# A change to a kernel

A Trainium2 kernel in Tile for eight cores. Each change is traced through the code before it is run; then its result is given, and at the end why.

## The inputs

From the reference program:

~~~python
kernel_name = 'mk_cond_seq_d2_seqx_r8_4e81e3'
~~~

The reference program's inputs, by name, type and shape, before any split over the cores:

~~~text
x: bfloat16 [2, 512, 144]
cond_1152: bfloat16 [2, 144]
L0_cond_w_adaln: bfloat16 [144, 864]
L0_cond_b_adaln: bfloat16 [864]
L0_cond_w_qkv: bfloat16 [144, 432]
L0_cond_b_qkv: bfloat16 [432]
L0_cond_w_proj: bfloat16 [144, 144]
L0_cond_b_proj: bfloat16 [144]
L0_cond_w_gate: bfloat16 [144, 4]
L0_cond_w1: bfloat16 [4, 144, 576]
L0_cond_b1: bfloat16 [4, 576]
L0_cond_w2: bfloat16 [4, 576, 144]
L0_cond_b2: bfloat16 [4, 144]
L1_cond_w_qkv: bfloat16 [144, 432]
L1_cond_b_qkv: bfloat16 [432]
L1_cond_w_proj: bfloat16 [144, 144]
L1_cond_b_proj: bfloat16 [144]
L1_cond_w_fc1: bfloat16 [144, 576]
L1_cond_b_fc1: bfloat16 [576]
L1_cond_w_fc2: bfloat16 [576, 144]
L1_cond_b_fc2: bfloat16 [144]
L1_cond_w_ada: bfloat16 [144, 864]
L1_cond_b_ada: bfloat16 [864]
~~~

## The kernel

This version passes the check below.

~~~python
import concourse.bass as bass
from concourse import mybir
from concourse.libnrt import (
    PhysicalAddress,
    get_dma_mask_from_physical,
    logical_to_physical_core_id,
)
from concourse.masks import make_identity
BF16 = mybir.dt.bfloat16
F16 = mybir.dt.float16
F32 = mybir.dt.float32
ALU = mybir.AluOpType
ACTF = mybir.ActivationFunctionType
AX = mybir.AxisListType
ENG = mybir.EngineType
C = 144
NTOK = 128
CA, CB = 128, 16
HC = C // 2
ROWS = (HC, HC + 1)
H, HD = 16, 9
PVH = 5
PA, PB = 14 * HD, 2 * HD
VW = H * (HD + 1)
E, HID = 4, 576
SCALE = float(HD) ** -0.5
EPS = 1e-6
EXP_SET = "natural_log_exp_and_others"
GELU_SET = "gelu_apprx_tanh_and_others"
def input_shard_spec():
    return {"x": ("core_a", None, None), "cond_1152": ("core_a", None)}
def _engines(src, dst, want, taken):
    free = get_dma_mask_from_physical(src, dst) & ~taken
    mine = [e for e in range(16) if free >> e & 1][:want]
    assert len(mine) == want
    return sum(1 << e for e in mine)
class _InOrder:
    def __init__(self, tc, eng):
        self._tc, self._eng = tc, eng
    def __getattr__(self, name):
        fn = getattr(self._eng, name)
        def call(*a, **k):
            ins = fn(*a, **k)
            self._tc.keep_in_program_order(ins)
            return ins
        return call
def kernel(tc, ins, outs):
    nc = tc.nc
    with (
        tc.tile_pool(name="sb", bufs=1) as sb,
        tc.tile_pool(name="wk", bufs=2) as wk,
        tc.tile_pool(name="pp", bufs=1, space=bass.MemoryType.PSUM) as pp,
    ):
        _Kernel(tc, nc, ins, outs[0], sb, wk, pp).run()
class _Kernel:
    def __init__(self, tc, nc, ins, out, sb, wk, pp):
        self.tc, self.nc, self.ins, self.out = tc, nc, ins, out
        self.sb, self.wk, self.pp = sb, wk, pp
        self.turn = {}
        self.V = _InOrder(tc, nc.vector)
        self.S = _InOrder(tc, nc.scalar)
        self.G = _InOrder(tc, nc.gpsimd)
        self.P = _InOrder(tc, nc.tensor)
    def T(self, name, shape, dt):
        return self.sb.tile(shape, dt, name=name, tag=name)
    BANKS = {"S": (0, 3), "M": (3, 1), "T": (4, 4)}
    def PS(self, tag, shape, dt, name):
        n = 1
        for d in shape[1:]:
            n *= d
        size = 2 if n * (2 if dt == F16 else 4) > 2048 else 1
        lo, num = self.BANKS[tag]
        at = -(-self.turn.get(tag, 0) // size) * size % num
        self.turn[tag] = at + size
        return self.pp.tile(shape, dt, tag=f"{tag}{at}_{size}_{name}", bufs=1, name=name, offset=(lo + at) * 2048)
    def mm2(self, dst, lhs, rhs):
        for c in range(2):
            self.P.matmul(dst, lhsT=lhs(c), rhs=rhs(c), start=c == 0, stop=c == 1)
    def mm2_first(self, tiles):
        for t in tiles:
            dst, lhs, rhs = t[0]
            self.P.matmul(dst, lhsT=lhs(0), rhs=rhs(0), start=True, stop=False)
        for t in tiles:
            dst, lhs, rhs = t[0]
            self.P.matmul(dst, lhsT=lhs(1), rhs=rhs(1), start=False, stop=True)
            for dst, lhs, rhs in t[1:]:
                self.mm2(dst, lhs, rhs)
    def warm(self, n):
        t = self.PS("S", [128, 512], F32, "warm")
        for _ in range(n):
            self.P.matmul(t[:], lhsT=self.zer[:, 0:128], rhs=self.zer[:], start=True, stop=True)
    def load_w(self, eng, t, w, b, cut=CA):
        eng.dma_start(out=t[0:cut, 0], in_=w[0:cut, :])
        eng.dma_start(out=t[0:C - cut, 1], in_=w[cut:C, :])
        if b is not None:
            eng.dma_start(out=t[C - cut:C - cut + 1, 1], in_=b[:].rearrange("(o n) -> o n", o=1))
    def load_ada(self, l, w, b):
        t = self.wada[l]
        self.nc.sync.dma_start(out=t[0:HC], in_=w[:, :].rearrange("(k p) n -> p k n", k=2))
        self.nc.sync.dma_start(out=t[HC:HC + 1, 1], in_=b[:].rearrange("(o n) -> o n", o=1))
    def transpose_z(self, z, zp, j):
        for c in range(2):
            self.P.transpose(out=zp[c][:, j * 128:(j + 1) * 128], in_=z[:, c * 128:(c + 1) * 128],
                             identity=self.ident[:])
    def modulation(self):
        mp = self.PS("T", [128, 4], F32, "modp")
        for i in range(4):
            lo = i // 2 * C + i % 2 * CA
            self.mm2(mp[:, i:i + 1], lambda c: self.wada[0][0:ROWS[c], c, lo:lo + 128],
                     lambda c: self.sc[0:ROWS[c], c:c + 1])
        for p in range(2):
            self.V.tensor_scalar(out=self.modT[:, 2 * p:2 * p + 2], in0=mp[:, 2 * p:2 * p + 2],
                                 scalar1=float(p), scalar2=None, op0=ALU.add)
    def scale_rows(self):
        sp = self.PS("S", [128, 3, C], F32, "scalep")
        for n, (l, p) in enumerate(((0, 4), (1, 1), (1, 4))):
            self.mm2(sp[:, n, :], lambda c: self.scb[0:ROWS[c], c, :],
                     lambda c: self.wada[l][0:ROWS[c], c, p * C:(p + 1) * C])
        return lambda: self.S.activation(self.srow[:], sp[:], ACTF.Identity, bias=self.one[:])
    def gate_rows(self, l, tag):
        self.gp = gp = self.PS(tag, [128, 2, C], F32, f"gatep{l}")
        for n, p in enumerate((2, 5)):
            self.mm2(gp[:, n, :], lambda c: self.scb[0:ROWS[c], c, :],
                     lambda c, p=p: self.wada[l][0:ROWS[c], c, p * C:(p + 1) * C])
    def gate_out(self, l):
        self.S.activation(self.gate[l][:], self.gp[:], ACTF.Copy)
    def fold_gate(self, pairs, gate):
        for d, s, (lo, hi) in pairs:
            shape = list(d.shape)
            gb = gate[lo:hi, :]
            for _ in range(len(shape) - 2):
                gb = gb.unsqueeze(1)
            self.G.tensor_tensor(out=d, in0=s, in1=gb.to_broadcast(shape), op=ALU.mult)
    def modulate(self, dst, zp):
        m = self.modT
        self.V.tensor_scalar(out=dst[0], in0=zp[0], scalar1=m[:, 2:3],
                             scalar2=m[:, 0:1], op0=ALU.mult, op1=ALU.add)
        self.S.activation(dst[1], zp[1], ACTF.Identity,
                          scale=m[0:CB, 3:4], bias=m[0:CB, 1:2])
    def rstd(self, rs, var):
        self.S.activation(rs, var, ACTF.Ln, bias=self.eps[:])
        self.S.activation(rs, rs, ACTF.Exp, scale=-0.5)
    def ln_apply(self, dst, src, mean, rs):
        self.V.tensor_scalar(out=dst, in0=src, scalar1=mean, scalar2=rs, op0=ALU.subtract, op1=ALU.mult)
    def ln_one(self, xt, l, shift, row, nm, dst, then_gelu):
        V = self.V
        st = self.wk.tile([128, 6], F32, name=f"st{nm}", tag="st1")
        mv = self.wk.tile([128, 2], F32, name=f"mv{nm}", tag="mv1")
        rs = self.wk.tile([128, 1], F32, name=f"rs{nm}", tag="rs1")
        V.bn_stats(st[:], xt)
        V.bn_aggr(mv[:], st[:])
        self.rstd(rs[:], mv[:, 1:2])
        if then_gelu:
            self.S.preload_act_table_set(GELU_SET)
        z = self.zpad[0]
        V.scalar_tensor_tensor(out=z[:, 0:C], in0=xt, scalar=mv[:, 0:1], in1=self.srow[:, row, :],
                               op0=ALU.subtract, op1=ALU.mult)
        dg = self.wk.tile([128, 128], F16, name=f"dg{nm}", tag="dg1")
        V.tensor_scalar(out=dg[:], in0=self.ident[:], scalar1=rs[:], scalar2=None, op0=ALU.mult)
        zp = [self.PS("S", [128, 128], F32, f"zp{nm}{c}") for c in range(2)]
        for c in range(2):
            lo = shift * C + c * CA
            for k in range(2):
                self.P.matmul(zp[c][:], lhsT=self.wada[l][0:ROWS[k], k, lo:lo + 128],
                              rhs=self.scb[0:ROWS[k], k, :], start=k == 0, stop=False)
        for c in range(2):
            self.P.matmul(zp[c][:], lhsT=z[:, c * 128:(c + 1) * 128], rhs=dg[:], start=False, stop=True)
        if then_gelu:
            self.warm(1)
        V.tensor_copy(out=dst[0], in_=zp[0][:])
        if then_gelu:
            V.tensor_copy(out=dst[1], in_=zp[1][0:CB, :])
        else:
            self.S.activation(dst[1], zp[1][0:CB, :], ACTF.Copy)
    def attention(self, l, rhs_q, rhs_k, lhs_v, late=lambda: None):
        P, V, S, G, PS = self.P, self.V, self.S, self.G, self.PS
        q4, qT, kT, vt, mpad, qA = self.q4, self.qT, self.kT, self.vt, self.mpad, self.qA
        tps, pts = {}, {}
        def wcols(w, c, g):
            return w[:, c, 4 * g:4 * g + 4, :].rearrange("p h d -> p (h d)")
        def mm_keys(dst, g, lo, hi):
            self.mm2(dst, lambda c: wcols(self.wkp, c, g), lambda c: rhs_k(c, lo, hi))
        def first_keys(lo, hi, on_act):
            kp = PS("S", [128, hi - lo], F32, f"kp{l}_0_{lo}")
            mm_keys(kp[:], 0, lo, hi)
            if on_act:
                S.activation(kT[:, 0, lo:hi], kp[:], ACTF.Copy)
            else:
                V.tensor_copy(out=kT[:, 0, lo:hi], in_=kp[:])
        def queries0():
            qp0 = PS("T", [128, 128], F32, f"qpa{l}")
            self.mm2(qp0[:], lambda c: wcols(self.wqp, c, 0), rhs_q)
            for i in (0, 2):
                V.tensor_tensor(out=q4[:, 0, i:i + 2], in0=qp0[:].unsqueeze(1).to_broadcast([128, 2, 128]),
                                in1=self.bmask[:, i:i + 2].unsqueeze(2).to_broadcast([128, 2, 128]), op=ALU.mult)
        def queries(tag):
            qp = PS(tag, [128, 3, 128], F32, f"qpb{l}")
            for g in range(1, 4):
                self.mm2(qp[:, g - 1, :], lambda c: wcols(self.wqp, c, g), rhs_q)
            S.activation(qT[:, 1:4, :], qp[:], ACTF.Copy)
            for i in range(4):
                r = slice(32 * i, 32 * i + 32)
                G.tensor_copy(out=q4[r, 1:4, i, :], in_=qT[r, 1:4, :])
        vp = None
        def values(js):
            for j in js:
                self.mm2(vp[:, j // 2, (j % 2) * VW:(j % 2 + 1) * VW], lambda c: lhs_v(c, j),
                         lambda c: self.wvp[:, c].rearrange("p h d -> p (h d)"))
        def values_out():
            S.activation(vt[:, :, 0:H, :].rearrange("p (a j) h d -> p a j (h d)", a=2),
                         vp[:, :, 0:2 * VW].rearrange("p a (j x) -> p a j x", j=2), ACTF.Copy)
        if l == 0:
            first_keys(0, 256, True)
            self.gate_rows(0, "T")
            queries0()
            first_keys(256, 512, True)
            queries("S")
            self.gate_out(0)
            vp = PS("T", [128, 2, 512], F32, f"vp{l}")
            values((0, 1))
            self.after_strips()
        else:
            queries0()
            queries("T")
            self.gate_rows(1, "M")
            self.gate_out(1)
            vp = PS("T", [128, 2, 512], F32, f"vp{l}")
            values((0,))
            first_keys(0, 128, True)
            k23 = PS("T", [128, 2, 512], F32, f"kp{l}_23")
            for g in (2, 3):
                mm_keys(k23[:, g - 2, 0:128], g, 0, 128)
            yield
            first_keys(128, 384, True)
            first_keys(384, 512, False)
            k1 = PS("S", [128, 512], F32, f"kp{l}_1")
            mm_keys(k1[:], 1, 0, 512)
            S.activation(kT[:, 1, :], k1[:], ACTF.Copy)
        om = None
        def score(u, k):
            g, i = u // 2, 2 * (u % 2) + k
            sp = PS("S", [128, 512], F32, f"s{l}_{u}_{k}")
            P.matmul(sp[:], lhsT=q4[:, g, i, :], rhs=kT[:, g, :], start=True, stop=True)
            V.tensor_reduce(out=mpad[:, u, 32 * i:32 * i + 1], in_=sp[:], axis=AX.X, op=ALU.max)
        def sub_max(u, qp=None):
            g, lo = u // 2, 64 * (u % 2)
            if qp is None:
                qp = om[:, 256:384] if u < 6 else PS("S", [128, 128], F32, f"qp{l}_{u}")
            if g == 0:
                for i in (lo // 32, lo // 32 + 1):
                    P.matmul(qp[:], lhsT=self.ident[:], rhs=q4[:, 0, i, :], start=i == lo // 32, stop=False)
            else:
                P.matmul(qp[:], lhsT=self.ident[:], rhs=qT[:, g, :], start=True, stop=False)
            P.matmul(qp[:], lhsT=mpad[:, u, :], rhs=self.ident[:], start=False, stop=True)
            if u < 7:
                S.activation(qA[lo:lo + 64, g, :], qp[lo:lo + 64, :], ACTF.Copy)
            else:
                V.tensor_copy(out=qA[lo:lo + 64, g, :], in_=qp[lo:lo + 64, :])
        def logits(u):
            g = u // 2
            tp = PS("T", [128, 2, 4, 128], F32, f"t{l}_{u}")
            for c in range(4):
                for k in range(2):
                    i = 2 * (u % 2) + k
                    r = slice(32 * i, 32 * i + 32)
                    P.matmul(tp[:, k, c, :], lhsT=kT[r, g, c * 128:(c + 1) * 128], rhs=qA[r, g, :],
                             start=True, stop=True)
            tps[u] = tp
        def exp(u, ks=(0, 1)):
            if u not in pts:
                pts[u] = self.wk.tile([128, 2, 4, 128], F16, name=f"p{l}_{u}", tag="pt", bufs=8)
            a, b = ks[0], ks[-1] + 1
            S.activation(pts[u][:, a:b], tps[u][:, a:b], ACTF.Exp, scale=SCALE)
        def pv(u):
            for k in range(2):
                h = 2 * u + k
                dst = opsum[:, h:h + PVH, :] if u < 7 else last[:, k:k + PVH, :]
                for c in range(4):
                    P.matmul(dst, lhsT=pts[u][:, k, c, :], rhs=vt[:, c, h:h + PVH, :], start=c == 0, stop=c == 3)
        score(0, 0)
        score(0, 1)
        if l == 0:
            k1 = PS("M", [128, 512], F32, f"kp{l}_1")
            mm_keys(k1[:], 1, 0, 512)
            S.activation(kT[:, 1, :], k1[:], ACTF.Copy)
            score(1, 0)
            values((2, 3))
            values_out()
            score(1, 1)
        else:
            values((1, 2, 3))
            values_out()
            score(1, 0)
            score(1, 1)
        if l == 0:
            k2 = PS("T", [128, 512], F32, f"kp{l}_2")
            mm_keys(k2[:], 2, 0, 512)
            qps = PS("T", [128, 2, 128], F32, "qp01")
            sub_max(0, qps[:, 0, :])
            S.activation(kT[:, 2, :], k2[:], ACTF.Copy)
            score(2, 0)
            score(2, 1)
            sub_max(1, qps[:, 1, :])
        else:
            om = PS("M", [128, 512], F32, f"om{l}")
            mm_keys(k23[:, 0, 128:], 2, 128, 512)
            sub_max(0)
            mm_keys(k23[:, 1, 128:], 3, 128, 512)
            S.activation(kT[:, 2:4, :], k23[:], ACTF.Copy)
            score(2, 0)
            score(2, 1)
        logits(0)
        for u in range(1, 8):
            if u == 1 and l == 0:
                exp(0)
                score(3, 0)
                k3 = PS("M", [128, 512], F32, f"kp{l}_3")
                mm_keys(k3[:], 3, 0, 512)
                S.activation(kT[:, 3, :], k3[:], ACTF.Copy)
                om = PS("M", [128, 512], F32, f"om{l}")
                score(3, 1)
                logits(1)
                continue
            sub_max(u)
            if u == 2:
                opsum = om[:, 0:(H + PVH - 1) * (HD + 1)].rearrange("p (h d) -> p h d", d=HD + 1)
            exp(u - 1)
            if u < 6:
                score(u + 2, 0)
                score(u + 2, 1)
            elif u == 6:
                pv(0)
            else:
                pv(1)
                pv(2)
            logits(u)
        exp(7, (0,))
        exp(7, (1,))
        for u in range(3, 7):
            pv(u)
        self.normalize(l, opsum, 0, 14)
        self.late_out = late()
        last = PS("S", [128, PVH + 1, HD + 1], F32, f"ol{l}")
        pv(7)
        self.normalize(l, last, 14, 16)
        self.warm(1)
        yield
    def normalize(self, l, src, lo, hi):
        n = hi - lo
        rcp = self.T(f"rcp{l}_{lo}", [128, n], F32)
        self.V.reciprocal(rcp[:], src[:, 0:n, HD])
        self.V.tensor_tensor(out=self.zpad[1][:, lo * HD:hi * HD].rearrange("p (h d) -> p h d", h=n),
                             in0=src[:, 0:n, 0:HD], in1=rcp[:].unsqueeze(2).to_broadcast([128, n, HD]),
                             op=ALU.mult)
    def attn_out(self, l, wp, after_proj, res_pe):
        V, S, P, PS = self.V, self.S, self.P, self.PS
        o = self.zpad[1]
        oa = PS("T", [128, 128], F16, f"oTa{l}")
        ob = PS("T", [128, 128], F16, f"oTb{l}")
        yp = PS("T", [128, C], F32, f"y{l}")
        P.transpose(out=oa[0:PA, :], in_=o[:, 0:PA], identity=self.ident[:])
        S.activation(self.oT[0:PA, 0, :], oa[0:PA, :], ACTF.Copy)
        for n, r in enumerate(res_pe):
            P.matmul(yp[:], lhsT=self.ident[:], rhs=r, start=n == 0, stop=False)
        P.transpose(out=ob[0:PB, :], in_=o[:, PA:C], identity=self.ident[:])
        V.tensor_copy(out=self.oT[0:PB, 1, :], in_=ob[0:PB, :])
        P.matmul(yp[:], lhsT=self.oT[0:PA, 0, :], rhs=wp[0:PA, 0, :], start=False, stop=False)
        P.matmul(yp[:], lhsT=self.oT[:, 1, :], rhs=wp[:, 1, :], start=False, stop=True)
        after_proj()
        return yp
    def run(self):
        tc, nc, ins, T, PS = self.tc, self.nc, self.ins, self.T, self.PS
        V, S, G, P = self.V, self.S, self.G, self.P
        sy = nc.sync
        S.preload_act_table_set(EXP_SET)
        pe_own = nc.tensor.partition_id() % 4
        xb = T("xb", [128, 4, C], BF16)
        sy.dma_start(out=xb[:], in_=ins["x"][0, :, :].rearrange("(p j) c -> p j c", j=4))
        self.eps = T("eps", [128, 1], F32)
        self.zer = T("zer", [128, 512], BF16)
        cond = T("cond", [HC, 2], BF16)
        V.memset(self.eps[:], EPS)
        cv = ins["cond_1152"][0, :]
        for k, eng in ((0, S), (1, G)):
            eng.dma_start(out=cond[:, k:k + 1], in_=cv[k * HC:(k + 1) * HC].rearrange("(p o) -> p o", o=1))
        self.wada = [T(f"wada{l}", [HC + 1, 2, 6 * C], BF16) for l in range(2)]
        V.memset(self.zer[:], 0.0)
        self.warm(5)
        self.load_ada(0, ins["L0_cond_w_adaln"], ins["L0_cond_b_adaln"])
        wqkv = [T(f"wqkv{l}", [128, 2, 3 * C], BF16) for l in range(2)]
        S.dma_start(out=wqkv[0][:, 0], in_=ins["L0_cond_w_qkv"][0:CA, :])
        G.dma_start(out=wqkv[0][0:CB, 1], in_=ins["L0_cond_w_qkv"][CA:C, :])
        G.dma_start(out=wqkv[0][CB:CB + 1, 1], in_=ins["L0_cond_b_qkv"][:].rearrange("(o n) -> o n", o=1))
        self.sc = sc = T("c_silu", [HC + 1, 2], F16)
        wqp = T("wqp", [128, 2, H, 32], F16)
        wkp = T("wkp", [128, 2, H, 32], F16)
        wvp = T("wvp", [128, 2, H, HD + 1], F16)
        hT0 = T("hT0", [128, 2, 512], F16)
        V.memset(wqp[:], 0.0)
        V.memset(wkp[:], 0.0)
        V.memset(wvp[:], 0.0)
        V.memset(hT0[:, 1, :], 0.0)
        V.memset(sc[:], 1.0)
        self.ident = T("ident", [128, 128], F16)
        G.memset(self.ident[:], 0.0)
        tc.keep_in_program_order(nc.gpsimd.affine_select(
            out=self.ident[:], in_=self.ident[:], pattern=[[-1, 128]], base=0, channel_multiplier=1,
            compare_op=ALU.not_equal, fill=1.0))
        G.memset(hT0[0:32, 1, :], 1.0)
        self.bmask = T("bmask", [128, 4], F16)
        G.memset(self.bmask[:], 0.0)
        for i in range(4):
            G.memset(self.bmask[32 * i:32 * i + 32, i:i + 1], 1.0)
        self.zpad = [T(f"zpad{i}", [128, 256], F16) for i in range(4)]
        for z in self.zpad:
            V.memset(z[:, C:256], 0.0)
        self.modT = T("modT", [128, 4], F32)
        self.srow = T("srow", [128, 3, C], F32)
        self.one = T("one", [128, 1], F32)
        G.memset(self.one[:], 1.0)
        self.gate = [T(f"gate{l}", [128, 2, C], F32) for l in range(2)]
        self.scb = T("c_bcast", [HC + 1, 2, 128], F16)
        def prep(l, dst, base, at):
            w = wqkv[l][:, :, base * C:(base + 1) * C].rearrange("p k (h d) -> p k h d", d=HD)
            G.tensor_copy(out=dst[:, 0, :, at:at + HD], in_=w[:, 0])
            G.tensor_copy(out=dst[0:CB + 1, 1, :, at:at + HD], in_=w[0:CB + 1, 1])
        one = T("brow", [32, 1], F32)
        G.memset(one[:], 1.0)
        tc.keep_in_program_order(nc.gpsimd.affine_select(
            out=one[:], in_=one[:], pattern=[[0, 1]], base=-CB, channel_multiplier=1,
            compare_op=ALU.is_equal, fill=0.0))
        G.tensor_scalar(out=wkp[0:32, 1, :, 0:1].rearrange("p h o -> p (h o)"),
                        in0=one[:].to_broadcast([32, H]), scalar1=-1.0, scalar2=None, op0=ALU.mult)
        G.tensor_copy(out=wvp[0:32, 1, :, HD:HD + 1].rearrange("p h o -> p (h o)"),
                      in_=one[:].to_broadcast([32, H]))
        st = T("st0", [128, 4, 6], F32)
        mv = T("mv0", [128, 4, 2], F32)
        rs = T("rs0", [128, 4], F32)
        ex = T("c_ex", [HC, 2], F32)
        S.activation(ex[:], cond[:], ACTF.Exp, scale=-1.0)
        V.bn_stats(st[:, 0, :], xb[:, 0, :])
        V.bn_stats(st[:, 1, :], xb[:, 1, :])
        V.bn_aggr(mv[:, 0, :], st[:, 0, :])
        V.tensor_scalar(out=ex[:], in0=ex[:], scalar1=1.0, scalar2=None, op0=ALU.add)
        V.bn_aggr(mv[:, 1, :], st[:, 1, :])
        self.rstd(rs[:, 0:2], mv[:, 0:2, 1])
        V.bn_stats(st[:, 2, :], xb[:, 2, :])
        V.reciprocal(ex[:], ex[:])
        V.bn_stats(st[:, 3, :], xb[:, 3, :])
        V.tensor_tensor(out=sc[0:HC, :], in0=cond[:], in1=ex[:], op=ALU.mult)
        V.bn_aggr(mv[:, 2, :], st[:, 2, :])
        V.bn_aggr(mv[:, 3, :], st[:, 3, :])
        self.rstd(rs[:, 2:4], mv[:, 2:4, 1])
        for j in range(2):
            self.ln_apply(self.zpad[j][:, 0:C], xb[:, j, :], mv[:, j, 0:1], rs[:, j:j + 1])
        self.modulation()
        for j in range(2, 4):
            self.ln_apply(self.zpad[j][:, 0:C], xb[:, j, :], mv[:, j, 0:1], rs[:, j:j + 1])
        prep(0, wqp, 0, 1)
        prep(0, wkp, 1, 1)
        G.tensor_copy(out=self.scb[:], in_=sc[:].unsqueeze(2).to_broadcast([HC + 1, 2, 128]))
        prep(0, wvp, 2, 0)
        self.mpad = T("mpad", [128, 8, 128], F16)
        G.memset(self.mpad[:].bitcast(F32), 0.0)
        self.q4 = T("q4", [128, 4, 4, 128], F16)
        G.memset(self.q4[:, 1:4].bitcast(F32), 0.0)
        zp = [[PS("S" if c else "T", [128, 256], F16, f"zp0_{i}{c}") for c in range(2)] for i in range(2)]
        for i in range(2):
            for j in range(2):
                self.transpose_z(self.zpad[2 * i + j], zp[i], j)
            cs = slice(i * 256, (i + 1) * 256)
            self.modulate((hT0[:, 0, cs], hT0[0:CB, 1, cs]), (zp[i][0][:], zp[i][1][0:CB, :]))
        self.turn["T"] += 1
        xown = T("xown", [128, C], BF16)
        pid = nc.sync.partition_id()
        sy.dma_start(out=xown[:],
                     in_=ins["x"][0, bass.ds((pid % 4) * 128, 128), :].rearrange("(p j) c -> j p c", j=4))
        wproj = [T(f"wproj{l}", [128, 2, C], BF16) for l in range(2)]
        self.load_w(sy, wproj[0], ins["L0_cond_w_proj"], ins["L0_cond_b_proj"], PA)
        wgate = T("wgate", [128, 2, E], BF16)
        w1 = T("w1", [128, 2, E, HID], BF16)
        w1d = ins["L0_cond_w1"]
        sy.dma_start(out=w1[:, 0], in_=w1d[:, 0:CA, :].rearrange("e c h -> c e h"))
        w2 = T("w2", [128, E, 5, C], BF16)
        w2d = ins["L0_cond_w2"]
        for e in range(E):
            sy.dma_start(out=w2[:, e, 0:4, :], in_=w2d[e, 0:512, :].rearrange("(k p) c -> p k c", p=128))
        sy.dma_start(out=w2[64:128, :, 4, :], in_=w2d[:, 512:576, :].rearrange("e p c -> p e c"))
        sy.dma_start(out=w2[0:1, :, 4, :], in_=ins["L0_cond_b2"][:, :].rearrange("(o e) c -> o e c", o=1))
        self.load_w(sy, wqkv[1], ins["L1_cond_w_qkv"], ins["L1_cond_b_qkv"])
        self.load_w(sy, wproj[1], ins["L1_cond_w_proj"], ins["L1_cond_b_proj"], PA)
        wf1 = T("wf1", [128, 2, HID], BF16)
        wf2 = T("wf2", [128, 5, C], BF16)
        wf2d = ins["L1_cond_w_fc2"]
        sy.dma_start(out=wf2[:, 0:4, :], in_=wf2d[0:512, :].rearrange("(k p) c -> p k c", p=128))
        sy.dma_start(out=wf2[64:128, 4, :], in_=wf2d[512:576, :])
        sy.dma_start(out=wf2[0:1, 4, :], in_=ins["L1_cond_b_fc2"][:].rearrange("(o c) -> o c", o=1))
        def late_loads():
            G.memset(wgate[:], 0.0)
            G.memset(w1[:, 1].bitcast(F32), 0.0)
            G.memset(wf1[:, 1].bitcast(F32), 0.0)
            self.load_w(sy, wgate, ins["L0_cond_w_gate"], None)
            sy.dma_start(out=w1[0:CB, 1], in_=w1d[:, CA:C, :].rearrange("e c h -> c e h"))
            sy.dma_start(out=w1[CB:CB + 1, 1], in_=ins["L0_cond_b1"][:, :].rearrange("(o e) h -> o e h", o=1))
            self.load_ada(1, ins["L1_cond_w_ada"], ins["L1_cond_b_ada"])
            self.load_w(sy, wf1, ins["L1_cond_w_fc1"], ins["L1_cond_b_fc1"])
        self.qT = T("qT", [128, 4, 128], F16)
        self.kT = T("kT", [128, 4, 512], F16)
        self.vt = T("vt", [128, 4, H + PVH - 1, HD + 1], F16)
        G.memset(self.vt[:, :, H:, :], 0.0)
        self.qA = T("qA", [128, 4, 128], F16)
        self.oT = T("oT", [128, 2, 128], F16)
        self.wqp, self.wkp, self.wvp = wqp, wkp, wvp
        own = hT0[:].rearrange("p c (j t) -> p c j t", j=4)
        at0 = self.attention(0, lambda c: own[:, c, :, bass.ds(pe_own * 32, 32)],
                             lambda c, lo, hi: hT0[:, c, lo:hi],
                             lambda c, j: hT0[:, c, j * 128:(j + 1) * 128],
                             late=self.scale_rows)
        self.after_strips = late_loads
        next(at0)
        G.memset(self.oT[:, 1, :], 0.0)
        G.memset(self.oT[0:32, 1, :], 1.0)
        wpf = [T(f"wpf{l}", [128, 2, C], F16) for l in range(2)]
        for l in range(2):
            G.memset(wpf[l][:, 1, :], 0.0)
        w2f = T("w2f", [128, E, 5, C], F16)
        G.memset(w2f[0:64, :, 4, :], 0.0)
        wf2f = T("wf2f", [128, 5, C], F16)
        G.memset(wf2f[0:64, 4, :], 0.0)
        hm = T("hm", [128, E, 5, 128], F16)
        hf_ = T("hf", [128, 5, 128], F16)
        G.memset(hm[0:64, :, 4, :], 0.0)
        G.memset(hm[0:1, :, 4, :], 1.0)
        G.memset(hf_[0:64, 4, :], 0.0)
        G.memset(hf_[0:1, 4, :], 1.0)
        hTm = T("hTm", [128, 2, 128], F16)
        G.memset(hTm[:, 1, :], 0.0)
        G.memset(hTm[0:32, 1, :], 1.0)
        hT1 = T("hT1", [128, 4, 2, 128], F16)
        G.memset(hT1[:, :, 1, :], 0.0)
        G.memset(hT1[0:32, :, 1, :], 1.0)
        oall = T("oall", [128, 2, 4, C], BF16)
        G.memset(oall[:], 0.0)
        def proj_pairs(l):
            return ((wpf[l][0:PA, 0, :], wproj[l][0:PA, 0, :], (0, PA)),
                    (wpf[l][0:PB + 1, 1, :], wproj[l][0:PB + 1, 1, :], (0, PB + 1)))
        self.fold_gate(proj_pairs(0), self.gate[0][:, 0, :])
        self.fold_gate([(w2f[:, e, 0:4, :], w2[:, e, 0:4, :], (0, 128)) for e in range(E)]
                       + [(w2f[lo:hi, :, 4, :], w2[lo:hi, :, 4, :], (lo, hi)) for lo, hi in ((64, 128), (0, 1))], self.gate[0][:, 1, :])
        prep(1, wqp, 0, 1)
        prep(1, wkp, 1, 1)
        prep(1, wvp, 2, 0)
        with tc.collective(replica_groups=[list(range(8))], shared_outs=[hT1[:], oall[:]], sems=3) as cc:
            self.rest(cc, xown, wpf, w1, w2f, wgate, wf1, wf2f, hm, hf_, hTm, hT1, oall, proj_pairs, wf2)
    def rest(self, cc, xown, wpf, w1, w2f, wgate, wf1, wf2f, hm, hf_, hTm, hT1, oall,
             proj_pairs, wf2):
        tc, nc, T, PS = self.tc, self.nc, self.T, self.PS
        V, S, G, P = self.V, self.S, self.G, self.P
        sem_h, sem_near, sem_far = cc.sems
        x1 = T("x1", [128, C], F32)
        def after_proj():
            self.late_out()
            self.warm(4)
        yp = self.attn_out(0, wpf[0], after_proj, (xown[:],))
        self.ln_one(yp[:], 0, 3, 0, "m", (hTm[:, 0, :], hTm[0:CB, 1, :]), True)
        def block(dst, w, lo):
            return dst, (lambda c: w[:, c, lo:lo + 128]), (lambda c: hTm[:, c, :])
        def hidden_tile(w, nm, k0=0, k1=4, tag="S"):
            p = PS(tag, [128, k1 - k0, 128], F32, f"h{nm}{k0}")
            return p, [block(p[:, k - k0, :], w, k * 128) for k in range(k0, k1)]
        def hidden(dst, w, nm, k0=0, k1=4, tag="S"):
            p, blocks = hidden_tile(w, nm, k0, k1, tag)
            for b in blocks:
                self.mm2(*b)
            gelu(dst[:, k0:k1, :], p[:])
        def gelu(dst, src):
            S.activation(dst, src, ACTF.Gelu_apprx_tanh)
        S.activation(x1[:], yp[:], ACTF.Copy)
        lg = T("lg", [128, 8], F32)
        V.memset(lg[:], -3.0e38)
        lp = PS("T", [128, E], F32, "lp")
        rp = PS("T", [128, E, 128], F32, "hrem")
        pa, ba = hidden_tile(w1[:, :, 0, :], "m0", 0, 2)
        pb, bb = hidden_tile(w1[:, :, 0, :], "m0", 2, 4)
        self.mm2_first([[(lp[:], lambda c: hTm[:, c, :], lambda c: wgate[:, c, :])], ba, bb,
                        [block(rp[:, e, :], w1[:, :, e, :], HID - 128) for e in range(E)]])
        gelu(hm[:, 0, 0:2, :], pa[:])
        gelu(hm[:, 0, 2:4, :], pb[:])
        V.tensor_copy(out=lg[:, 0:E], in_=lp[:])
        top = T("top", [128, 8], F32)
        V.max(out=top[:], in_=lg[:])
        nmid = T("nmid", [128, 1], F32)
        V.tensor_scalar(out=nmid[:], in0=top[:, 0:1], scalar1=top[:, 1:2], scalar2=-0.5, op0=ALU.add, op1=ALU.mult)
        msk = T("msk", [128, E], F32)
        V.tensor_scalar(out=msk[:], in0=lg[:, 0:E], scalar1=top[:, 1:2], scalar2=0.5, op0=ALU.is_ge, op1=ALU.mult)
        th = T("th", [128, E], F32)
        S.activation(th[:], lg[:, 0:E], ACTF.Tanh, bias=nmid[:])
        gelu(hm[64:128, :, 4, :], rp[64:128])
        hidden(hm[:, 1, 0:4, :], w1[:, :, 1, :], "m1")
        hidden(hm[:, 2, 0:4, :], w1[:, :, 2, :], "m2", tag="M")
        cw = T("cw", [128, E], F32)
        V.scalar_tensor_tensor(out=cw[:], in0=th[:], scalar=1.0, in1=msk[:], op0=ALU.add, op1=ALU.mult)
        x2 = T("x2", [128, C], F32)
        acc = [x1]
        def expert(e):
            ep = PS("T", [128, C], F32, f"ep{e}")
            for n, k in enumerate((4, 0, 1, 2, 3)):
                P.matmul(ep[:], lhsT=hm[:, e, k, :], rhs=w2f[:, e, k, :], start=n == 0, stop=n == 4)
            V.scalar_tensor_tensor(out=x2[:], in0=ep[:], scalar=cw[:, e:e + 1], in1=acc[0][:], op0=ALU.mult, op1=ALU.add)
            acc[0] = x2
        expert(0)
        expert(1)
        hidden(hm[:, 3, 0:4, :], w1[:, :, 3, :], "m3", 0, 2)
        hidden(hm[:, 3, 0:4, :], w1[:, :, 3, :], "m3", 2, 4)
        S.preload_act_table_set(EXP_SET)
        expert(2)
        expert(3)
        self.warm(6)
        self.ln_one(x2[:], 1, 0, 1, "a", (hT1[:, 0, 0, :], hT1[0:CB, 0, 1, :]), False)
        for arm in tc.SwitchCoreId([ENG.Pool]):
            me = arm.pa.phys
            chip = me - me % 8
            taken, transfers = 0, []
            for d in (1, 2, 3):
                pd = chip + ((me % 8) ^ d)
                m = _engines(me, pd, 5, taken)
                taken |= m
                pa = PhysicalAddress.from_phys(pd)
                transfers.append(bass.RemoteDMATransfer(
                    dma_engine_mask=m,
                    pieces=[([src], [bass.Dst(dst, rid=arm.pa.rid, pnc=pa.pnc, write_sem=sem_h.sem)])
                            for src, dst in ((hT1[:, 0, 0, :], hT1[:, d, 0, :]),
                                             (hT1[0:CB, 0, 1, :], hT1[0:CB, d, 1, :]))]))
            cc.remote_dma_fused(transfers)
        at1 = self.attention(1, lambda c: hT1[:, 0, c, :],
                             lambda c, lo, hi: hT1[:, lo // 128:hi // 128, c, :],
                             lambda c, j: hT1[:, j, c, :],
                             late=lambda: None)
        next(at1)
        self.warm(2)
        cc.wait_inc(sem_h, 15, acquire=[hT1[:, 1:4]])
        next(at1)
        self.fold_gate(proj_pairs(1), self.gate[1][:, 0, :])
        self.fold_gate([(wf2f[:, 0:4, :], wf2[:, 0:4, :], (0, 128))]
                       + [(wf2f[lo:hi, 4, :], wf2[lo:hi, 4, :], (lo, hi)) for lo, hi in ((64, 128), (0, 1))],
                       self.gate[1][:, 1, :])
        xhi = T("xhi", [128, C], F16)
        xlo = T("xlo", [128, C], F16)
        G.tensor_copy(out=xhi[:], in_=x2[:])
        G.tensor_tensor(out=xlo[:], in0=x2[:], in1=xhi[:], op=ALU.subtract)
        x3 = T("x3", [128, C], F32)
        yp = self.attn_out(1, wpf[1], lambda: self.warm(4), (xhi[:], xlo[:]))
        self.ln_one(yp[:], 1, 3, 2, "f", (hTm[:, 0, :], hTm[0:CB, 1, :]), True)
        pa, ba = hidden_tile(wf1, "f", 0, 2)
        pb, bb = hidden_tile(wf1, "f", 2, 4)
        rp = PS("T", [128, 128], F32, "frem")
        self.mm2_first([ba, [block(rp[:], wf1, HID - 128)], bb])
        gelu(hf_[:, 0:2, :], pa[:])
        gelu(hf_[64:128, 4, :], rp[64:128])
        gelu(hf_[:, 2:4, :], pb[:])
        V.tensor_copy(out=x3[:], in_=yp[:])
        fp = PS("T", [128, C], F32, "fp")
        for n, k in enumerate((4, 0, 1, 2, 3)):
            P.matmul(fp[:], lhsT=hf_[:, k, :], rhs=wf2f[:, k, :], start=n == 0, stop=n == 4)
        xo = T("xo", [128, C], BF16)
        V.tensor_tensor(out=xo[:], in0=fp[:], in1=x3[:], op=ALU.add)
        for arm in tc.SwitchCoreId([ENG.Pool]):
            me = arm.pa.phys
            rank = arm.logical % 8
            root = logical_to_physical_core_id(arm.logical - rank, arm.node_id_4, trn_type="TRN2")
            assert root // 8 == me // 8
            if rank == 0:
                for j in range(4):
                    nc.gpsimd.tensor_copy(out=oall[0:32, 0, j, :], in_=xo[32 * j:32 * j + 32, :])
                cc.wait_inc(sem_near, 3 * 8, acquire=[oall[:, 0]])
                cc.wait_inc(sem_far, 4 * 8, acquire=[oall[:, 1]])
            else:
                pa = PhysicalAddress.from_phys(root)
                r = rank % 4
                sem_out = sem_far if rank // 4 else sem_near
                cc.remote_dma_fused([bass.RemoteDMATransfer(
                    dma_engine_mask=_engines(me, root, 8, 0),
                    pieces=[([xo[32 * j:32 * j + 32, :]],
                             [bass.Dst(oall[32 * r:32 * r + 32, rank // 4, j, :], rid=arm.pa.rid, pnc=pa.pnc,
                                       write_sem=sem_out.sem)]) for j in range(4)])])
        for b, eng in ((0, nc.sync), (1, nc.scalar)):
            eng.dma_start(out=self.out[b].rearrange("(p j) c -> p (j c)", j=4),
                          in_=oall[:, b].rearrange("p j c -> p (j c)"))
~~~

## The check

Each version is built for the chip and then run in the instruction-level simulator with its race detector on. The run must end, and the outputs must be finite and agree with the reference within bounds. A version can fail by a data race, a semaphore race, a deadlock, NaN or inf, wrong values, a read of memory that it has not written, or a refusal by the build. The simulator fills memory that was never written with NaN and refuses most reads of bytes that still belong to an earlier tile. Tile gives a tile its slot at its first write; tiles of one tag take their slots in the order in which the code first writes them, while other ready work may be reordered; a deadlock over slots is found when the kernel is built.

## Change 1, to the kernel above

~~~diff
--- before.py
+++ after.py
@@ -180,19 +180,20 @@
             return w[:, c, 4 * g:4 * g + 4, :].rearrange("p h d -> p (h d)")
         def mm_keys(dst, g, lo, hi):
             self.mm2(dst, lambda c: wcols(self.wkp, c, g), lambda c: rhs_k(c, lo, hi))
-        def first_keys(lo, hi, on_act):
-            kp = PS("S", [128, hi - lo], F32, f"kp{l}_0_{lo}")
-            mm_keys(kp[:], 0, lo, hi)
-            if on_act:
-                S.activation(kT[:, 0, lo:hi], kp[:], ACTF.Copy)
-            else:
-                V.tensor_copy(out=kT[:, 0, lo:hi], in_=kp[:])
+        def first_keys(lo, hi, on_act=True, tag="S"):
+            kp = PS(tag, [128, hi - lo], F32, f"kp{l}_0_{lo}")
+            dst = kT[:, 0, lo:hi]
+            return ((kp[:], lambda c: wcols(self.wkp, c, 0), lambda c: rhs_k(c, lo, hi)),
+                    (lambda: S.activation(dst, kp[:], ACTF.Copy)) if on_act else
+                    (lambda: V.tensor_copy(out=dst, in_=kp[:])))
         def queries0():
             qp0 = PS("T", [128, 128], F32, f"qpa{l}")
-            self.mm2(qp0[:], lambda c: wcols(self.wqp, c, 0), rhs_q)
-            for i in (0, 2):
-                V.tensor_tensor(out=q4[:, 0, i:i + 2], in0=qp0[:].unsqueeze(1).to_broadcast([128, 2, 128]),
-                                in1=self.bmask[:, i:i + 2].unsqueeze(2).to_broadcast([128, 2, 128]), op=ALU.mult)
+            def out():
+                for lo, hi in ((0, 1), (1, 2), (2, 4)):
+                    n = hi - lo
+                    V.tensor_tensor(out=q4[:, 0, lo:hi], in0=qp0[:].unsqueeze(1).to_broadcast([128, n, 128]),
+                                    in1=self.bmask[:, lo:hi].unsqueeze(2).to_broadcast([128, n, 128]), op=ALU.mult)
+            return (qp0[:], lambda c: wcols(self.wqp, c, 0), rhs_q), out
         def queries(tag):
             qp = PS(tag, [128, 3, 128], F32, f"qpb{l}")
             for g in range(1, 4):
@@ -201,6 +202,8 @@
             for i in range(4):
                 r = slice(32 * i, 32 * i + 32)
                 G.tensor_copy(out=q4[r, 1:4, i, :], in_=qT[r, 1:4, :])
+        def part_score(sp, lo, hi):
+            P.matmul(sp[:, lo:hi], lhsT=q4[:, 0, 0, :], rhs=kT[:, 0, lo:hi], start=True, stop=True)
         vp = None
         def values(js):
             for j in js:
@@ -210,37 +213,52 @@
             S.activation(vt[:, :, 0:H, :].rearrange("p (a j) h d -> p a j (h d)", a=2),
                          vp[:, :, 0:2 * VW].rearrange("p a (j x) -> p a j x", j=2), ACTF.Copy)
         if l == 0:
-            first_keys(0, 256, True)
+            mm, out = first_keys(0, 256)
+            self.mm2(*mm)
+            out()
             self.gate_rows(0, "T")
-            queries0()
-            first_keys(256, 512, True)
+            mk, k_out = first_keys(256, 512)
+            mq, q_out = queries0()
+            self.mm2_first([[mk], [mq]])
+            k_out()
+            q_out()
             queries("S")
             self.gate_out(0)
             vp = PS("T", [128, 2, 512], F32, f"vp{l}")
             values((0, 1))
             self.after_strips()
         else:
-            queries0()
+            mm, out = queries0()
+            self.mm2(*mm)
+            out()
             queries("T")
             self.gate_rows(1, "M")
             self.gate_out(1)
             vp = PS("T", [128, 2, 512], F32, f"vp{l}")
             values((0,))
-            first_keys(0, 128, True)
+            mm, out = first_keys(0, 128)
+            self.mm2(*mm)
+            out()
             k23 = PS("T", [128, 2, 512], F32, f"kp{l}_23")
             for g in (2, 3):
                 mm_keys(k23[:, g - 2, 0:128], g, 0, 128)
+            s00 = PS("S", [128, 512], F32, f"s{l}_0_0")
+            part_score(s00, 0, 128)
             yield
-            first_keys(128, 384, True)
-            first_keys(384, 512, False)
+            for part in ((128, 384, True, "S"), (384, 512, False, "M")):
+                mm, out = first_keys(*part)
+                self.mm2(*mm)
+                out()
+            self.turn["S"] += 1
             k1 = PS("S", [128, 512], F32, f"kp{l}_1")
             mm_keys(k1[:], 1, 0, 512)
             S.activation(kT[:, 1, :], k1[:], ACTF.Copy)
         om = None
-        def score(u, k):
+        def score(u, k, sp=None):
             g, i = u // 2, 2 * (u % 2) + k
-            sp = PS("S", [128, 512], F32, f"s{l}_{u}_{k}")
-            P.matmul(sp[:], lhsT=q4[:, g, i, :], rhs=kT[:, g, :], start=True, stop=True)
+            if sp is None:
+                sp = PS("S", [128, 512], F32, f"s{l}_{u}_{k}")
+                P.matmul(sp[:], lhsT=q4[:, g, i, :], rhs=kT[:, g, :], start=True, stop=True)
             V.tensor_reduce(out=mpad[:, u, 32 * i:32 * i + 1], in_=sp[:], axis=AX.X, op=ALU.max)
         def sub_max(u, qp=None):
             g, lo = u // 2, 64 * (u % 2)
@@ -277,7 +295,12 @@
                 dst = opsum[:, h:h + PVH, :] if u < 7 else last[:, k:k + PVH, :]
                 for c in range(4):
                     P.matmul(dst, lhsT=pts[u][:, k, c, :], rhs=vt[:, c, h:h + PVH, :], start=c == 0, stop=c == 3)
-        score(0, 0)
+        if l == 0:
+            score(0, 0)
+        else:
+            part_score(s00, 128, 384)
+            part_score(s00, 384, 512)
+            score(0, 0, s00)
         score(0, 1)
         if l == 0:
             k1 = PS("M", [128, 512], F32, f"kp{l}_1")
~~~

### Trace

1. The diff, hunk by hunk.
 - `first_keys` now takes a tag, allocates its tile and returns a matmul triple plus a copy closure. It touches `kT[:, 0, lo:hi]` and banks S or M.
 - `queries0` returns its triple and a closure. The mask product is three V instructions (0:1, 1:2, 2:4) instead of two.
 - `part_score` is new: a matmul into columns of a given score tile from `q4[:, 0, 0, :]` and `kT[:, 0, lo:hi]`.
 - Layer 0 interleaves the second key group with the query group through `mm2_first`.
 - Layer 1 allocates `s00` under S before the yield and writes columns 0:128. After it, keys 384:512 move to M, and `self.turn["S"] += 1`.
 - `score` accepts a ready tile. Layer 1 completes `s00` with 128:384 and 384:512 and reduces it.

2. Closures: is a tile or bound read late and wrong? `kp`, `dst`, `lo`, `hi` are locals of one `first_keys` call, so each returned lambda holds its own. The loop `for part in (...)` runs `mm` and `out` before rebinding them. In `queries0`, the loop names `lo, hi` live inside `out`, and the query triple uses only `c`. `s00` is bound only for l == 1 and is used only in the else branch. These close.

3. `mm2_first([[mk], [mq]])`: does each element have the expected form? `t[0]` unpacks to `dst, lhs, rhs`, and both triples have three members; `t[1:]` is empty. The P order is mk c=0 (start), mq c=0 (start), mk c=1 (stop), mq c=1 (stop). Two groups are open at once. The Trainium skill's PSUM page says that a start clears written-bits over the whole bank on its quadrants, so sharing a bank would break the first group. `kp` is under S (banks 0 to 2) and `qp0` under T (banks 4 to 7), so the clears never meet.

4. Layer 0 allocation order: S was kp 0, kp 256, qpb; it is still kp 0, kp 256, qpb. T was gatep0, qpa0, vp; it is unchanged. `k_out` runs on ScalarE and `q_out` on VectorE, each after both groups stop. Nothing on P before the stops waits for either closure.

5. The three mask products: for (0,1), n = 1, the output is `q4[:, 0, 0:1]` of [128, 1, 128]; in0 is `qp0` broadcast to the same shape, and in1 is `bmask[:, 0:1]` broadcast. For (1,2) the same shape recurs, and for (2,4) n = 2. All four head slots are written, as before. There is one PSUM input and one SBUF input, both starting at partition 0, and the output is SBUF F16, so VectorE may take it.

6. S rotation in layer 1, the place for a deadlock. Every S tile has size 1: `scalep` is 1728 bytes and the score tiles are 2048. Call the slot of `kp1_0_0` s. Before it come `warm(6)`, zp a0 and zp a1, at s-3, s-2, s-1.
 - kp 0:128: s.
 - `s00`: s+1, last held by zp a0 (s-2), read by `V.tensor_copy` in `ln_one`.
 - `self.warm(2)` in `rest`, one PS call: s+2, last held by zp a1, read by ScalarE.
 - kp 128:384: s+3 = s, after the copy of kp 0:128.
 - The `+= 1` skips s+4 = s+1, exactly the bank of `s00`.
 - `k1`: s+5 = s+2, after the warm tile.
 - score(0,1): s+6 = s.
 - score(1,0): s+7 = s+1, allocated after the reduce of `s00` is written in the code.

7. Could the increment leave `turn` in a bad form? `at + size` is at most 3, the increment makes it at most 4, and the next call takes `% 3`. With at = 2, turn is 4 and the next slot is 1, which is two past 2 modulo 3. Correct.

8. Is later alignment shifted? Formerly kp, warm, 128, 384, k1, s00, then s01 as the seventh tile (s+6). Now s01 also falls on s+6. So `qp`, `ol1`, `warm` and the rest keep their slots.

9. Keys 384:512 in M. BANKS M is bank 3 alone. Its previous tile is `gatep1`, read by `gate_out(1)` before the yield. Its next is `om1`, allocated after `values_out` and the scores, and first written by P in `sub_max(0)`. The copy out on V, `V.tensor_copy(out=dst, in_=kp[:])`, stands earlier in V's order than the reduces, so `om1` waits only on earlier work. [128, 128] F32 is 512 bytes, which fits.

10. `part_score(s00, 0, 128)` before the yield: are its operands written? `q4[:, 0, 0, :]` comes from `queries0`'s `out()`, and `kT[:, 0, 0:128]` from `first_keys(0, 128)`'s `out()`, both called earlier in this branch. Only the core's own tokens `hT1[:, 0]` feed it, so nothing remote is read ahead of `cc.wait_inc(sem_h, 15, ...)`. P stalls on ScalarE's and VectorE's copies, neither of which needs a later P instruction.

11. Do three starts in one bank damage `s00`? Columns 0:128, 128:384 and 384:512 each get one matmul with start and stop. The later start clears bits over the bank, but the PSUM page says only bits are cleared and data stays. No later matmul accumulates into those columns. The columns sum to 128 + 256 + 128 = 512, so the reduce reads no unwritten word.

12. The last parts: `part_score(s00, 128, 384)` reads `kT` written by ScalarE, and 384:512 reads what VectorE wrote. Both copies precede them in the code, and Tile adds the waits. The ScalarE copy of `kT[:, 1]` needs `k1`, which P issues before these matmuls, so no cycle arises.

13. `score(0, 0, s00)` gives g = 0, i = 0, so the reduce lands in `mpad[:, 0, 0:1]`, the same column as before. The lhs `q4[:, 0, 0, :]` is the same head. The values equal one 512-wide matmul, as columns are independent. The tile passes as `sp`, and `sp[:]` works as it did.

14. Layer 1's early write to `kT` and `q4` against layer 0's readers: these tiles were already rewritten at these points before the change, and the only added access is a read by P after the write. Tile orders the P read, and the next write of `q4[:, 0]` or `kT[:, 0, 0:128]` does not occur.

15. Weighing: no fault was met. The riskiest new access is `s00` held open across the yield while S rotates over three banks; `self.turn["S"] += 1`, with keys 384:512 moved to M, keeps every other tile off its bank until the reduce. The forecast is a pass.

Verdict before the run: it passes the check (chance of passing: 92 in 100).

### Result

The version passed the check.

## Why change 1 passed

A near version deadlocked:

~~~text
concourse.bass_interp.DeadlockException: Deadlock detected!
Tile kp1_0_384_1351 (needed by I-1352, InstMatmult from kernel.py::43) is waiting for a slot of tag 'S1_1_kp1_0_384' of pool 'pp' (bufs=1); live tiles on the bytes of that tag's free slots: s1_0_0_1341.
If tiles on the same bytes must be live at the same time, give one of them other bytes, for example with offset= or a larger ring window.
Core 0, ins I-1353, InstMatmult from kernel.py::43 deadlocked waiting for instruction I-1352, InstMatmult from kernel.py::43 to start in instruction I-1353
[cut]
~~~

From that version to this one:

~~~diff
--- before.py
+++ after.py
@@ -181,6 +181,6 @@
         def mm_keys(dst, g, lo, hi):
             self.mm2(dst, lambda c: wcols(self.wkp, c, g), lambda c: rhs_k(c, lo, hi))
-        def first_keys(lo, hi, on_act=True):
-            kp = PS("S", [128, hi - lo], F32, f"kp{l}_0_{lo}")
+        def first_keys(lo, hi, on_act=True, tag="S"):
+            kp = PS(tag, [128, hi - lo], F32, f"kp{l}_0_{lo}")
             dst = kT[:, 0, lo:hi]
             return ((kp[:], lambda c: wcols(self.wkp, c, 0), lambda c: rhs_k(c, lo, hi)),
@@ -246,9 +246,10 @@
             part_score(s00, 0, 128)
             yield
-            for part in ((128, 384, True), (384, 512, False)):
+            for part in ((128, 384, True, "S"), (384, 512, False, "M")):
                 mm, out = first_keys(*part)
                 self.mm2(*mm)
                 out()
-            k1 = PS("M", [128, 512], F32, f"kp{l}_1")
+            self.turn["S"] += 1
+            k1 = PS("S", [128, 512], F32, f"kp{l}_1")
             mm_keys(k1[:], 1, 0, 512)
             S.activation(kT[:, 1, :], k1[:], ACTF.Copy)
~~~

The easiest place to break was `s00`. Its first columns are written before `yield`, but its only reader, the `V.tensor_reduce` in `score(0, 0, s00)`, comes after the rest of group 0's keys and after `k1`. Any S tile that lands on its bank in between must wait for that reduce.

Call the bank of `kp1_0_0` s. Then `s00` holds s+1, `warm(2)` takes s+2, and keys 128:384 take s again. In the near version keys 384:512 were next under S, so they fell on s+1. The message says so: `kp1_0_384_1351` waits under `S1_1_kp1_0_384`, and the live tile is `s1_0_0_1341`, which puts s at 0. The cycle is that the reduce needs the last part of `s00`, that part needs `kT[:, 0, 384:512]`, and those keys need the bank.

Here `(384, 512, False, "M")` sends those keys to bank 3, whose `gatep1` was already read by `gate_out(1)`. `self.turn["S"] += 1` then steps over s+1, so `k1` gets s+2 and `score(0, 1)` gets s. Without the increment `k1` would take s+1 ahead of the reduce and likely deadlock too (not run). The rule, from the code and the message: a tile at a fixed offset needs the earlier tile on those bytes to be finished.

On a chip. No chip run of this version is shown, and a pass in the simulator leaves that open.

The trace in hindsight. Step 6 decided it: its slots s, s+1, s+2, s, a skipped s+1, then s+2 and s recount correctly, and the near version's message bears the count out: it shows `s00` live on the bank (S1) that keys 384:512, the third S tile after it there, came to take. Step 8 recounts too: the former order also put `s1_0_1` at s+6. Step 9's account of bank 3 holds, since `om1` is first written in `sub_max(0)`, after the copy of keys 384:512. Step 11's three separate starts in one bank rest on the PSUM page and the disjoint columns, 128 + 256 + 128 = 512. The result settles, for the simulator, the doubts of steps 3 and 11 on written-bits and of step 10 on the order of P.

To carry over. When a PSUM tile is begun earlier and read much later, recount the rotation of its tag for every tile allocated between its first write and its last read, and check that none lands on its bank if that read depends on it.
